# Overflow gathers in the cells and linear layers: index column copied one trip ahead, and the far-row matmul of the kept-cell layers moved within its accumulation group

A Trainium2 kernel in raw Bass, reviewed for correctness before it was run.

## The reference

~~~python
import numpy as np
import jax
import jax.numpy as jnp
def _softmax(x, axis=-1):
    return jax.nn.softmax(x, axis=axis)
def _gelu(x):
    return jax.nn.gelu(x, approximate=True)
def _silu(x):
    return jax.nn.silu(x)
def _sigmoid(x):
    return jax.nn.sigmoid(x)
def _layernorm(x, axis=-1, eps=1e-05):
    m = jnp.mean(x, axis=axis, keepdims=True)
    v = jnp.var(x, axis=axis, keepdims=True)
    return (x - m) / jnp.sqrt(v + eps)
def _scatter_add(tgt, idx, src, axis=0):
    return tgt.at[idx].add(src)
def _segment_sum(src, seg, n):
    return jax.ops.segment_sum(src, seg, n)
kernel_name = 'mk_gnn_preln_d2_gnn_r16_b816f7'
def setup_inputs(seed: int=0):
    np.random.seed(seed)
    _w = jnp.asarray
    def _rec_inputs():
        import jax
        import jax.numpy as jnp
        _gk = jax.random.key(seed)
        x = -0.000202 + 1 * jax.random.normal(jax.random.fold_in(_gk, 1), (6250, 128), jnp.float32)
        _s = jax.random.randint(jax.random.fold_in(_gk, 2), (100000,), 0, 6250, jnp.int32)
        _d = jax.random.randint(jax.random.fold_in(_gk, 3), (100000,), 0, 6250, jnp.int32)
        _loop = jnp.arange(6250, dtype=jnp.int32)
        src = jnp.concatenate([_s, _d, _loop])
        dst = jnp.concatenate([_d, _s, _loop])
        _o = jnp.argsort(dst, stable=True)
        src = src[_o]
        dst = dst[_o]
        return (x, src, dst)
    x, src, dst = _rec_inputs()
    def _L0_gnn_setup():
        import jax, jax.numpy as jnp
        import numpy as np
        N = 3125
        E = 50000
        D = 128
        L = 2
        EPS = 1e-05
        def _layer_norm(y, g, b):
            mu = jnp.mean(y, axis=-1, keepdims=True)
            var = jnp.mean((y - mu) ** 2, axis=-1, keepdims=True)
            return (y - mu) * jax.lax.rsqrt(var + EPS) * g + b
        key = jax.random.key(seed)
        ks = jax.random.split(key, 16)
        x = jax.random.normal(ks[0], (N, D), dtype=jnp.float32)
        edge_index = jax.random.randint(ks[1], (2, E), 0, N, dtype=jnp.int64)
        s = 1.0 / np.sqrt(D)
        s2 = 1.0 / np.sqrt(2 * D)
        return {'x': x, 'edge_index': edge_index, 'W_enc': jax.random.normal(ks[2], (D, D), jnp.float32) * s, 'b_enc': jnp.zeros((D,), jnp.float32), 'msg_W1': jax.random.normal(ks[3], (L, D, 2 * D), jnp.float32) * s2, 'msg_b1': jnp.zeros((L, D), jnp.float32), 'msg_W2': jax.random.normal(ks[4], (L, D, D), jnp.float32) * s, 'msg_b2': jnp.zeros((L, D), jnp.float32), 'upd_W': jax.random.normal(ks[5], (L, D, 2 * D), jnp.float32) * s2, 'upd_b': jnp.zeros((L, D), jnp.float32), 'ln_g': jnp.ones((L, D), jnp.float32), 'ln_b': jnp.zeros((L, D), jnp.float32), 'W_out': jax.random.normal(ks[6], (D, D), jnp.float32) * s, 'b_out': jnp.zeros((D,), jnp.float32)}
    _L0_gnn_all = _L0_gnn_setup()
    _L0_gnn_in = {k: v for k, v in _L0_gnn_all.items() if k in ('W_enc', 'b_enc', 'msg_W1', 'msg_b1', 'msg_W2', 'msg_b2', 'upd_W', 'upd_b', 'ln_g', 'ln_b', 'W_out', 'b_out')}
    del _L0_gnn_all
    def _L1_gnn_setup():
        import jax, jax.numpy as jnp
        import numpy as np
        NUM_LAYERS = 3
        HIDDEN = 128
        N_NODES = 3125
        N_EDGES = 37500
        key = jax.random.key(seed)
        ks = jax.random.split(key, 5)
        x = jax.random.normal(ks[0], (N_NODES, HIDDEN), dtype=jnp.float32)
        edge_index = jax.random.randint(ks[1], (2, N_EDGES), 0, N_NODES, dtype=jnp.int32)
        scale = 1.0 / np.sqrt(HIDDEN)
        Wl = jax.random.uniform(ks[2], (NUM_LAYERS, HIDDEN, HIDDEN), jnp.float32, -scale, scale)
        bl = jnp.zeros((NUM_LAYERS, HIDDEN), dtype=jnp.float32)
        Wr = jax.random.uniform(ks[3], (NUM_LAYERS, HIDDEN, HIDDEN), jnp.float32, -scale, scale)
        return {'x': x, 'edge_index': edge_index, 'Wl': Wl, 'bl': bl, 'Wr': Wr}
    _L1_gnn_all = _L1_gnn_setup()
    _L1_gnn_in = {k: v for k, v in _L1_gnn_all.items() if k in ('Wl', 'bl', 'Wr')}
    del _L1_gnn_all
    return {'x': x, 'src': src, 'dst': dst, 'L0_gnn_W_enc': _L0_gnn_in['W_enc'], 'L0_gnn_b_enc': _L0_gnn_in['b_enc'], 'L0_gnn_msg_W1': _L0_gnn_in['msg_W1'], 'L0_gnn_msg_b1': _L0_gnn_in['msg_b1'], 'L0_gnn_msg_W2': _L0_gnn_in['msg_W2'], 'L0_gnn_msg_b2': _L0_gnn_in['msg_b2'], 'L0_gnn_upd_W': _L0_gnn_in['upd_W'], 'L0_gnn_upd_b': _L0_gnn_in['upd_b'], 'L0_gnn_ln_g': _L0_gnn_in['ln_g'], 'L0_gnn_ln_b': _L0_gnn_in['ln_b'], 'L0_gnn_W_out': _L0_gnn_in['W_out'], 'L0_gnn_b_out': _L0_gnn_in['b_out'], 'L1_gnn_Wl': _L1_gnn_in['Wl'], 'L1_gnn_bl': _L1_gnn_in['bl'], 'L1_gnn_Wr': _L1_gnn_in['Wr']}
def reference(x, src, dst, L0_gnn_W_enc, L0_gnn_b_enc, L0_gnn_msg_W1, L0_gnn_msg_b1, L0_gnn_msg_W2, L0_gnn_msg_b2, L0_gnn_upd_W, L0_gnn_upd_b, L0_gnn_ln_g, L0_gnn_ln_b, L0_gnn_W_out, L0_gnn_b_out, L1_gnn_Wl, L1_gnn_bl, L1_gnn_Wr):
    import jax
    import jax.numpy as jnp
    def _L0_gnn_ref(x, edge_index, W_enc, b_enc, msg_W1, msg_b1, msg_W2, msg_b2, upd_W, upd_b, ln_g, ln_b, W_out, b_out):
        import jax, jax.numpy as jnp
        import numpy as np
        N = 3125
        E = 50000
        D = 128
        L = 2
        EPS = 1e-05
        def _layer_norm(y, g, b):
            mu = jnp.mean(y, axis=-1, keepdims=True)
            var = jnp.mean((y - mu) ** 2, axis=-1, keepdims=True)
            return (y - mu) * jax.lax.rsqrt(var + EPS) * g + b
        h = x @ W_enc.T + b_enc
        row, col = (edge_index[0], edge_index[1])
        n_layers = msg_W1.shape[0]
        for l in range(n_layers):
            m = jnp.concatenate([h[row], h[col]], axis=-1)
            m = jax.nn.relu(m @ msg_W1[l].T + msg_b1[l])
            m = m @ msg_W2[l].T + msg_b2[l]
            agg = jax.ops.segment_sum(m, col, num_segments=h.shape[0])
            upd = jnp.concatenate([h, agg], axis=-1) @ upd_W[l].T + upd_b[l]
            h = _layer_norm(h + upd, ln_g[l], ln_b[l])
        return h @ W_out.T + b_out
    def _L1_gnn_ref(x, edge_index, Wl, bl, Wr):
        import jax, jax.numpy as jnp
        import numpy as np
        NUM_LAYERS = 3
        HIDDEN = 128
        N_NODES = 3125
        N_EDGES = 37500
        src = edge_index[0]
        dst = edge_index[1]
        n = x.shape[0]
        deg = jax.ops.segment_sum(jnp.ones(src.shape[0], dtype=x.dtype), dst, num_segments=n)
        inv_deg = (1.0 / jnp.maximum(deg, 1.0))[:, None]
        h = x
        for i in range(NUM_LAYERS):
            agg = jax.ops.segment_sum(h[src], dst, num_segments=n) * inv_deg
            h = agg @ Wl[i].T + bl[i] + h @ Wr[i].T
            if i < NUM_LAYERS - 1:
                h = jax.nn.relu(h)
        return h
    edge_index = jnp.stack([src, dst])
    h = jnp.maximum(_layernorm(x, axis=-1), 0.0)
    x = x + _L0_gnn_ref(h, edge_index, L0_gnn_W_enc, L0_gnn_b_enc, L0_gnn_msg_W1, L0_gnn_msg_b1, L0_gnn_msg_W2, L0_gnn_msg_b2, L0_gnn_upd_W, L0_gnn_upd_b, L0_gnn_ln_g, L0_gnn_ln_b, L0_gnn_W_out, L0_gnn_b_out)
    h = jnp.maximum(_layernorm(x, axis=-1), 0.0)
    x = x + _L1_gnn_ref(h, edge_index, L1_gnn_Wl, L1_gnn_bl, L1_gnn_Wr)
    return x
_drawn_inputs = setup_inputs
def setup_inputs(seed=0):
    import zlib
    import numpy as np
    out = dict(_drawn_inputs(seed))
    spreads = {'L0_gnn_b_enc': (0.0, 0.1),
     'L0_gnn_msg_b1': (0.0, 0.1),
     'L0_gnn_msg_b2': (0.0, 0.1),
     'L0_gnn_upd_b': (0.0, 0.8),
     'L0_gnn_ln_g': (1.0, 0.2),
     'L0_gnn_ln_b': (0.0, 0.1),
     'L0_gnn_b_out': (0.0, 0.1),
     'L1_gnn_bl': (0.0, 0.1)}
    factors = {}
    for name, (base, spread) in spreads.items():
        noise = np.random.default_rng([zlib.crc32(name.encode()), seed]).standard_normal(out[name].shape)
        drawn = base * np.exp(spread * noise) if base else spread * noise
        out[name] = jnp.asarray(drawn.astype(out[name].dtype))
    for name, factor in factors.items():
        out[name] = (out[name] * factor).astype(out[name].dtype)
    return out
~~~

## The kernel before

This version passed the check below.

Parts that the change does not touch are left out, as marked.

~~~python
from contextlib import ExitStack
import concourse.bass as bass
from concourse import mybir
F32 = mybir.dt.float32
BF16 = mybir.dt.bfloat16
F16 = mybir.dt.float16
I32 = mybir.dt.int32
U8 = mybir.dt.uint8
F32R = mybir.dt.float32r
ALU = mybir.AluOpType
ACT = mybir.ActivationFunctionType
AX = mybir.AxisListType.X
N = 6250
E = 206250
D = 128
P = 125
NT = N // P
ET = E // P
PAIRS = ET // 2
L0 = 2
L1 = 3
EPS = 1e-5
PARTS = 3
ROW = PARTS * D
CP = 2
CROW = CP * D
TOP = 14
LP = 2
STACKED = 96
W = D + 1
CELL = 128
GROUP = 4
PAIRED = NT // 2
BODY = 2 * NT // GROUP
FIRST = [0, NT // GROUP]
LAST = [(NT - 1) // GROUP, BODY - 1]
RING = 5
MARKED = [4, 4, 4, 4, 4, 5]
BATCH = len(MARKED)
MARKS = 3
BEGIN = [sum(MARKED[:n]) for n in range(BATCH + 1)]
KEPT = 25
KEPT_BUFFERS = 4
CHUNKS = 2 * NT // KEPT
WIDE = 112
SAMPLE = 33
RG = 4
RK = 10
COLS = RG * RK
BOTH = 2 * COLS
SORTS = NT // 2
FORE = RK // 2
IDLE_STATS = 40
WIN = 128 * RK
GW = 32
KS = (NT + 3) // 4
HALVES = [list(range(0, 6)), list(range(6, KS))]
SPARE = KS - 1
SPARE_J = 3
BAND = GW // 2
FULL = NT // 4
VISIT = [len(ks) for ks in HALVES]
SLOT = [0, 1, 2, 0, 1, 2, 3]
SPAN = [3, 4]
CELL_RING = 4
LEAD = 8
PAY = 30
KW = 14
TURNED = KS * RG
TURN_TO = 64
FOLD = NT // 4 * 2
MAGIC = 1.5 * 2.0 ** 23
assert ET % SAMPLE == 0 and BODY % RING == 0 and 4 * FULL + 2 == NT and KS == FULL + 1
assert NT * P == N and ET * P == E and NT % 2 == 0 and ET % 2 == 0
ENC, MSG, UPD_H, UPD_M, OUT, LIN_L, LIN_R = 0, 1, 5, 7, 9, 10, 13
NW = 16
CONSTANTS = 31
B_1, B_UPD, B_OUT, B_LIN = 0, 2, 4, 5
NB = 8
C_B2, C_G, C_B, C_ENC = 0, L0, 2 * L0, 3 * L0
NC = 3 * L0 + 1
LOADS = NW + L0 + NC + NB
PB = 5
TB = 10
NB_LOOPS = NT // TB
assert NB_LOOPS * TB == NT and TB % 2 == 0 and TB % PB == 0
DUOS = NT // 2
PER = TB // 2
TURN, MULT, SPLIT, LOW, TABLE = PER + 1, PER + 2, PER + 3, PER + 4, 2 * PER + 3
# ... lines 90 to 107 left out
def build(nc, x, src, dst, W_enc, b_enc, msg_W1, msg_b1, msg_W2, msg_b2, upd_W, upd_b, ln_g, ln_b,
          W_out, b_out, Wl, bl, Wr, out):
    with ExitStack() as ctx:
        def sb(name, shape, dt=F32):
            return ctx.enter_context(nc.sbuf_tensor(name, shape, dt))
        def sem(name):
            return ctx.enter_context(nc.semaphore(name))
        table_dram = [nc.dram_tensor(f"table_{n}", [N, CROW], F16, kind="Internal").ap() for n in "ab"]
        sums_dram = [nc.dram_tensor(f"sums_{u}", [N + P, W], F32, kind="Internal").ap() for u in range(2)]
        rows_dram = nc.dram_tensor("rows_of_h", [N, LP * D], F16, kind="Internal").ap()
        nodes_dram = nc.dram_tensor("nodes_of_h", [N, D], F32, kind="Internal").ap()
        far_dram = nc.dram_tensor("rows_far", [N, CROW], F16, kind="Internal").ap()
        cells_dram = nc.dram_tensor("cells_kept", [PAIRED, 128, 2 * NT * 126], F16, kind="Internal").ap()
        slots_dram = [nc.dram_tensor(f"slots_turned_{n}", [NT + 2, KS, RG * CELL], dt, kind="Internal").ap() for n, dt in (("from", F16), ("to", U8))]
        regroup_dram = nc.dram_tensor("slots_regrouped", [128, 2, RG, NT * KS], BF16, kind="Internal").ap()
        stack_dram = nc.dram_tensor("rows_stacked", [RG * GW, NT, CROW], F16, kind="Internal").ap()
        Hf = sb("Hf", [128, (NT + 1) * D])
        Hs = Hf[0:P, :].rearrange("p (t d) -> p t d", d=D)
        H = Hs[:, 1:NT + 1, :]
        AGGf = sb("AGGf", [128, (NT + 1) * W])
        AGGs = AGGf[0:P, :].rearrange("p (t d) -> p t d", d=W)
        AGG = AGGs[:, 1:NT + 1, :]
# ... lines 130 to 132 left out
        TAB = tabf[0:P, :].bitcast(BF16).rearrange("p (n t c d) -> p n t c d", n=2, t=NT, c=PARTS)
        TABQ = tabf[:, 0:NT * 2 * D].bitcast(F16).rearrange("p (n t e) -> p n t e", n=2, t=NT)
        TABH = tabf[0:P, 0:NT * 2 * D].bitcast(F16).rearrange("p (n t c d) -> p n t c d", n=2, t=NT, c=CP)
        TABL = tabf[0:P, 0:NT * LP * D // 2].bitcast(F16).rearrange("p (t c d) -> p t c d", t=NT, c=LP)
# ... lines 137 to 139 left out
        GSUM = [tabf[0:P, u * NT * D:(u + 1) * NT * D].rearrange("p (t d) -> p t d", d=D) for u in range(2)]
        HT = Hf.rearrange("p (t d) -> p t d", d=D)[:, 1:NT + 1, 0:P]
        X = tabf[0:P, NT * 2 * D:NT * 3 * D].rearrange("p (t d) -> p t d", d=D)
        XT = tabf[:, NT * 2 * D:NT * 3 * D].rearrange("p (t d) -> p t d", d=D)[:, :, 0:P]
# ... lines 144 to 167 left out
        reach = sb("reach", [128, 8, L1])
        reachi = sb("reachi", [128, 2, L1], I32)
        acc = sb("acc", [P, 2, D])
        ones_bf = sb("ones_bf", [128, 128], BF16)
        ident_bf = sb("ident_bf", [128, 128], BF16)
        ident_h = sb("ident_h", [128, 128], F16)
        growth = sb("growth", [128, 3])
        unscale = sb("unscale", [128, L0])
        below_bf = sb("below_bf", [128, 128], BF16)
        col1 = sb("col1", [128, 128], BF16)
        row1 = sb("row1", [128, 1])
        band = sb("band", [128, BOTH], BF16)
        in_band = sb("in_band", [128, 1])
        tilec = sb("tilec", [128, 2, NT + 2])
        junk = sb("junk", [P, 1])
        zrow = sb("zrow", [P, W])
        to_slots = sb("to_slots", [128, RG, NT + 1, KS], BF16)
        row32 = sb("row32", [CP * GW, 1])
        colg = sb("colg", [128, 126], BF16)
        ovidx = sb("ovidx", [128, PAIRED], I32)
        ovto = sb("ovto", [128, NT])
        ovcur = sb("ovcur", [128, 2], I32)
        ovrow = sb("ovrow", [128, LP * D], F16)
        ovone = sb("ovone", [128, 2, 126], F16)
        lo = sb("lo", [1, RG * (NT + 2)])
        loi = sb("loi", [1, RG * (NT + 2)], I32)
        placed = sb("placed", [128, 2])
        missing = sb("missing", [1, 2])
        missingi = sb("missingi", [1, 1], I32)
        arena_words = 11808
        STAGE_USED = 2 * 2 * 128 + 3 * 2 * D + 3 * 2 * 2 * D + 3 * 2 * D
        STAGE_WORDS = PB * 2 * D * 4 + 4 * 128
        arena = sb("arena", [128, arena_words])
        kept_words = KEPT * 126 // 2
        KEPT_AT = 4 * 128
        assert KEPT_AT + KEPT_BUFFERS * kept_words <= arena_words and CHUNKS % KEPT_BUFFERS == 0
        def carver(memory, words):
            at = [0]
# ... lines 206 to 225 left out
        inverse = raised
        scalei = lifted.bitcast(I32)
        carve = carver(arena, STAGE_WORDS)
        hT = carve([128, 2, 2, 128])
# ... lines 230 to 234 left out
        carve = carver(arena, arena_words)
        srci = carve([P, ET], I32)
        dsti = carve([P, ET], I32)
        sidx = carve([P, 2], I32)
        didx = carve([P, 2], I32)
        widx = carve([P, 2], I32)
        dcol = carve([P, 2])
        drep = carve([P, 2, P])
# ... lines 243 to 282 left out
        from_slots = carve([128, RG, NT, KS], BF16)
        ovint = carve([128, RG, PAIRED], I32)
        squares_lin = carve([128, 2 * L1, D])
        bias2_lin = carve([1, 2, D])
        carve = carver(Hf, NT * D)
        dstl = carve([P, ET], I32)
        samp = carve([P, NT])
        carve = carver(AGGf, NT * W)
        less = carve([P, NT, RG * (NT + 2)], BF16)
        carve = carver(arena, arena_words)
        win = carve([128, 2, BOTH], I32)
        node = carve([128, 2, BOTH])
        s_of = carve([128, 2, BOTH])
# ... lines 296 to 308 left out
        quot = carve([128, 2, 3, BOTH])
        first = carve([128, 2, 3, BOTH])
        keep = carve([128, BOTH])
        code = carve([128, BOTH])
# ... lines 313 to 324 left out
        b2rep = carve([D, L0 + 1, P])
        counti = carve([128, 128], I32)
        rowi = carve([128, 1], I32)
        tilei = carve([128, 2, NT + 2], I32)
        junki = carve([P, 1], I32)
        STb = carve([TURNED, 2, 2, CELL], F16)
        STu = carve([128, 2, CELL // 2], F32).bitcast(U8).rearrange("p v (u e) -> p v u e", u=2)[:, :, :, 0:CELL]
        starts_at = carve([128, RG, NT + 2])
        xn = carve([P, 2, D])
        psum = ctx.enter_context(nc.psum_tensor("psum", [128, 8, 512], F32))
# ... lines 335 to 422 left out
        o_ovr = sem("sort_overflow_ranked")
        o_move = sem("sort_slots_regrouped")
        f_pad = sem("cells_spare_table_rows_cleared")
        o_slot = sem("sort_slots_ready")
# ... lines 427 to 444 left out
        f_add = [sem(f"cells_part_added{n}") for n in range(2)]
        f_ovi = sem("cells_overflow_index_copied")
        f_over = sem("cells_overflow_rows_gathered")
        f_far = sem("cells_overflow_rows_ready_for_tiles")
        h_rows = sem("linear_rows_stored")
        l_list = sem("linear_slots_loaded")
        l_ovi = sem("linear_overflow_index_copied")
        l_ovr = sem("linear_overflow_rows_gathered")
        l_ovo = [sem(f"linear_overflow_onehots_ready{u}") for u in range(2)]
        l_ovd = [sem(f"linear_overflow_rows_summed{u}") for u in range(2)]
# ... lines 455 to 523 left out
        def window(eng, at, u, g):
            start = eng.value_load(loi[0:1, at], min_val=0, max_val=E - WIN)
            c = u * COLS + g * RK
            for n, ends in enumerate((src, dst)):
                eng.dma_start(win[:, n, c:c + RK], ends[bass.ds(start, WIN)].rearrange("(p t) -> p t", p=128)).then_inc(o_win, 16)
        def sort_sp(sp, load_weights):
            def windows(at):
# ... lines 531 to 534 left out
            for g in range(RG):
                window(sp, slice(g * (NT + 2), g * (NT + 2) + 1), 0, g)
            for part in range(2):
                sp.wait_ge(o_read, part + 1)
                windows(lambda g, u: slice(g * (NT + 2) + u + 2 * part + 2, g * (NT + 2) + u + 2 * part + 3))
                load_weights(part)
            with sp.Fori(2, SORTS - 1) as i:
                sp.wait_ge(o_read, i + 1)
                windows(lambda g, u: bass.ds(i * 2 + (g * (NT + 2) + u + 2), 1))
            sp.wait_ge(o_flag, 1)
            for n, held in enumerate((from_slots, to_slots)):
                for j in range(RG):
                    sp.dma_start(regroup_dram[:, n, j].rearrange("(g r) e -> r g e", g=RG),
                                 held[j * GW:(j + 1) * GW, :, 0:NT].rearrange("r g t k -> r g (t k)")).then_inc(o_move, 16)
            for g in range(RG):
                sp.dma_start(ovidx[g * GW:(g + 1) * GW], ovint[SPARE_J * GW:(SPARE_J + 1) * GW, g, :]).then_inc(o_move, 16)
        def sort_pool(pool, prepare_weights, scale_weights):
            step = Steps(pool, o_pool)
            def starts(m, v):
                hold(pool, "pool", o_s, m + 1)
                q = [quot[:, v, k, :] for k in range(3)]
                f = [first[:, v, k, :] for k in range(3)]
                a = step.did(pool.tensor_scalar(q[0], s_of[:, v], 0.25, -0.375, ALU.mult, ALU.add))
                step.did(pool.tensor_scalar(f[0], s_of[:, v], float(GW), 1.0, ALU.mult, ALU.add))
                hold(pool, "pool", o_pool, a)
                a = step.did(pool.tensor_scalar(q[1], q[0], MAGIC, None, ALU.add))
                hold(pool, "pool", o_pool, a)
                a = step.did(pool.tensor_scalar(q[2], q[1], MAGIC, None, ALU.subtract))
                hold(pool, "pool", o_pool, a)
                a = step.did(pool.tensor_scalar(f[1], q[2], float(4 * GW), None, ALU.mult))
                hold(pool, "pool", o_pool, a)
# ... lines 566 to 575 left out
        def sort_pe(pe, prepare_weights):
# ... lines 577 to 582 left out
            def ranks(n, u, starting=False):
# ... lines 584 to 591 left out
                for g in range(RG):
                    if g % 2 == 0 and not starting:
                        pe.wait_ge(o_rkc, n * 2 + (g // 2 - 1))
                    bk = psRank[:, g, :].rearrange("p (k c) -> p k c", k=RK)
# ... lines 596 to 762 left out
        def sort_dve(dve, input_step):
# ... lines 764 to 985 left out
            both = ovf.rearrange("p g (q w) -> p g q w", w=2)
            step.did(dve.tensor_tensor(ovint[spare], both[spare, :, :, 0], both[spare, :, :, 1], ALU.add))
            step.last()
            dve.sem_inc(o_flag, 1)
# ... lines 990 to 994 left out
        def group_done(i, k, pos, extra=0):
            return i * BODY + (BODY + k * (PAIRED * BODY + extra) + pos + 1)
        def batch_of(pos):
            return max(n for n in range(BATCH) if BEGIN[n] <= pos)
# ... lines 999 to 1034 left out
        def cells_sp(sp, l):
# ... lines 1036 to 1048 left out
            for w in range(2):
                if w and l == 0:
                    sp.wait_ge(s_h, 1 + NB_LOOPS)
                for half in range(2):
# ... lines 1053 to 1065 left out
            for h in range(2):
                kk = 2 * l + h
                def ask(i, w):
                    for half in range(2):
                        lists(kk, 1 - w, half, bass.ds(i * 2 + (w + 2), 1), i * 4 + part_done(kk, w - 1, half))
                        if half == 0:
                            stack(1 - w, bass.ds(i * 2 + (w + 1), 1), i * 2 + (2 + tiles_before(kk, True) + w))
                def pair(i):
                    for w in range(2):
# ... lines 1075 to 1100 left out
        def linear_factors(pool):
# ... lines 1102 to 1125 left out
            power_of_two(reach[:, 3, :], squared, reach[:, 1, :], reach[:, 2, :])
            a = step.did(pool.tensor_scalar(reach[:, 4, :], reach[:, 3, :].bitcast(I32), -0.5, float((2 * (127 + TOP) + 127) << 22),
                                            ALU.mult, ALU.add))
            hold(pool, "pool", s_factor, a)
            a = step.did(pool.tensor_copy(reachi[:, 0, :], reach[:, 4, :]))
            hold(pool, "pool", s_factor, a)
            power_of_two(reach[:, 5, :], reachi[:, 0, :].bitcast(F32), reach[:, 1, :], reach[:, 2, :])
            a = step.did(pool.tensor_scalar(reach[:, 6, :], reach[:, 5, :].bitcast(I32), -1.0, float(254 << 23), ALU.mult, ALU.add))
            hold(pool, "pool", s_factor, a)
            pool.tensor_copy(reachi[:, 1, :], reach[:, 6, :]).then_inc(s_mean, 1)
            for l in range(L1):
                pool.tensor_scalar(wT[:, LIN_L + l, :], wT[:, LIN_L + l, :], reach[:, 5, l:l + 1], None, ALU.mult).then_inc(s_lin, 1)
        def scaled_means(pool):
            hold(pool, "pool", s_mean, 2)
            for l in range(L1):
                pool.tensor_scalar(invdegs[l][:, 1:NT + 1], invdeg[:], reachi[0:P, 1, l:l + 1].bitcast(F32), None, ALU.mult).then_inc(s_mean, 1)
        def cells_pool(pool, l):
            hold(pool, "pool", m_low, (l + 1) * DUOS)
            hold(pool, "pool", m_self, (l + 1) * DUOS)
            pool.memset(msgs[:, :, :, D:W], 1.0).then_inc(f_one, 1)
            linear_factors(pool) if l == 0 else scaled_means(pool)
            if l == 0:
                hold(pool, "pool", o_move, 48 * RG)
            def far_rows(t):
                pool.tensor_copy(ovcur[:, 0:1], ovidx[:, bass.ds(t, 1)]).then_inc(f_ovi, 1)
                hold(pool, "pool", f_ovi, t + (l * PAIRED + 1))
                pool.indirect_dma_start(ovrows.rearrange("p c d -> p (c d)"), None, far_dram,
                                        bass.IndirectOffsetOnAxis(ap=ovcur[:, 0:1], axis=0)).then_inc(f_over, 16)
            kk = 2 * l + 1
            hold(pool, "pool", f_table, 32 * NB_LOOPS * (l + 1))
            with pool.Fori(0, PAIRED) as i:
                hold(pool, "pool", f_gat, i * (2 * VISIT[1]) + visit_done(-1, kk, VISIT[1] - 1, 2))
                far_rows(i)
                pool.wait_ge(f_over, i * 16 + (l * PAIRED + 1) * 16)
                pool.sem_inc(f_far, 2)
        def cells_pe(pe, l):
            for h in range(2):
                kk = 2 * l + h
                n, ks = VISIT[h], HALVES[h]
                def gather(i, pos):
                    at, tile = pos % n, pos // n
                    if at in (0, 3):
                        pe.wait_ge(f_toN, i * 2 + part_done(kk, tile, part_of(at)))
                    if ks[at] == SPARE:
                        pe.wait_ge(f_far, i + (l * NT + tile + 1))
                    b, k = SLOT[at], ks[at]
                    part = part_of(at)
                    for g in range(RG):
                        here = (at - 3 * part) * RG * CELL + g * CELL
                        for p in range(CP):
                            for j in range(RG):
                                q = j * GW
                                s = 4 * k + j
                                if s < NT:
                                    fr, rows = toN[part][:, here + q:here + q + GW], TABH[:, 0, s, p, :]
                                elif j == SPARE_J:
                                    fr, rows = ident_h[:, g * GW:(g + 1) * GW], ovrows[:, p, :]
                                else:
                                    continue
                                pe.matmul(psCell[b][q:q + GW, g * D:(g + 1) * D], fr, rows, start=g == 0 and p == 0, stop=False,
                                          tile_position=(0, q), skip_group_check=True)
                        for j in range(RG):
                            q = j * GW
                            m = pe.matmul(psCell[b][q:q + GW, g * D:(g + 1) * D], toB[part][:, here + q:here + q + GW], cur[:, part, g, :],
                                          start=g == 0 and 4 * k + j >= NT and j != SPARE_J, stop=True,
                                          tile_position=(0, q), skip_group_check=True)
                    m.then_inc(f_gat, 1)
                def scatter(i, pos):
                    pe.wait_ge(f_msg, visit_done(i, kk, pos))
                    half = part_of(pos)
                    first = pos in (0, 3)
                    if first:
                        pe.wait_ge(f_toE, i * 2 + marks_done(kk, 0, half))
                    for g in range(RG):
                        q = g * GW
                        m = pe.matmul(psA[half][q:q + GW, 0:W], toE[half][:, pos - 3 * half, g, :], msgs[:, SLOT[pos], g, 0:W], start=first,
                                      stop=pos == part_end(kk, half), tile_position=(0, q), skip_group_check=True)
                    m.then_inc(f_sca, 1)
# ... lines 1204 to 1236 left out
        def cells_dve(dve, l):
            for h in range(2):
# ... lines 1239 to 1249 left out
                def by_slot(i, w, tile, half):
                    count = positions(kk, half)
                    grid = [128, count, RG, GW]
                    at = slice(w + tile, w + tile + 1) if isinstance(i, int) else bass.ds(i * 2 + (w + tile), 1)
                    k0 = HALVES[h][3 * half]
                    dve.wait_ge(f_sca, i * (2 * n) + visit_done(w + tile - 1, kk, part_end(kk, half)))
# ... lines 1256 to 1269 left out
                with dve.Fori(0, NT // 2) as i:
                    for w in range(2):
                        by_node(i, w, 0, 1)
                        sums(1, bass.ds(i * 2 + w, 1), i * (2 * n) + visit_done(w - 1, kk, n - 1), i * 2 + (kk * NT + w + 1))
                        by_slot(i, w, 0, 1)
                        by_node(i, w, 1, 0)
                        sums(0, bass.ds(i * 2 + (w + 1), 1), i * (2 * n) + visit_done(w, kk, 2), i * 2 + (kk * (NT + 1) + w + 2))
                        by_slot(i, w, 1, 0)
                sums(1, slice(NT, NT + 1), visit_done(NT - 1, kk, n - 1), (kk + 1) * NT + 1)
# ... lines 1279 to 1281 left out
        def kept_chunk(i, l, c):
            return i * CHUNKS + ((l - 1) * PAIRED * CHUNKS + c)
        def linear_sp(sp, l):
            if l == 0:
                with sp.Fori(0, PAIRED) as i:
                    for pos in range(BODY):
                        sp.wait_ge(l_Cc, group_done(i, 0, pos))
                        sp.dma_start(cells_dram[bass.ds(i, 1), :, pos * GROUP * 126:(pos + 1) * GROUP * 126].rearrange("o p e -> (o p) e"),
                                     cells[:, pos % RING].rearrange("p c e -> p (c e)")).then_inc(l_keep[pos % RING], 16)
                for kept_slot in l_keep:
                    sp.wait_ge(kept_slot, 16 + 16 * (PAIRED * BODY // RING))
                return
            if l == 1:
                sp.wait_ge(p_done, NT + 1)
            def loads(i):
                for c in range(CHUNKS):
                    sp.wait_ge(l_chunk, kept_chunk(i, l, c) + 1)
                    sp.dma_start(kept[c % KEPT_BUFFERS], cells_dram[bass.ds(i, 1), :, c * KEPT * 126:(c + 1) * KEPT * 126]
                                 .rearrange("o p e -> (o p) e")).then_inc(l_load[c % KEPT_BUFFERS], 16)
            if l < L1 - 1:
                with sp.Fori(0, PAIRED) as i:
                    loads(i)
                return
            for b in range(NB_LOOPS):
                with sp.Fori(b * PER, (b + 1) * PER) as i:
                    loads(i)
                if b:
                    sp.wait_ge(p_done, (NT + 1) * l + 1 + TB * b)
                    store_result(sp, slice((b - 1) * TB, b * TB))
        def linear_pool(pool, l):
            def own_slots(tile, u):
                at = u * NT
                for a in range(2):
                    pool.tensor_copy(curS2[:, at:at + 4 * FULL, a, :].rearrange("p (k j) e -> p k j e", j=RG),
                                     regroup[:, a, :, tile, 0:FULL].rearrange("p j o k -> p k j o").to_broadcast([128, FULL, RG, 2]))
                    o = pool.tensor_copy(curS2[:, at + 4 * FULL:at + NT, a, :], regroup[:, a, 0:2, tile, FULL].to_broadcast([128, 2, 2]))
                o.then_inc(l_own, 1)
            def far_rows(i):
                hold(pool, "pool", l_ovd[1], i + (l * PAIRED + 1))
                pool.tensor_copy(ovcur[:, 0:1], ovidx[:, bass.ds(i, 1)]).then_inc(l_ovi, 1)
                hold(pool, "pool", l_ovi, i + (l * PAIRED + 1))
                pool.indirect_dma_start(ovrow[:], None, rows_dram, bass.IndirectOffsetOnAxis(ap=ovcur[:, 0:1], axis=0)
                                        ).then_inc(l_ovr, 16)
            if l == 0:
                pool.memset(cells[:], 0.0).then_inc(l_clear, 1)
                hold(pool, "pool", l_clear, 1)
                hold(pool, "pool", l_list, 16)
                pool.memset(regroup[:, :, :, NT, :], 0.0).then_inc(l_clear, 1)
                hold(pool, "pool", l_clear, 2)
                pool.tensor_copy(ovto[:], regroup[:, 1, SPARE_J, 0:NT, SPARE]).then_inc(l_clear, 1)
                hold(pool, "pool", s_tab, (l + 1) * NB_LOOPS)
                own_slots(slice(0, 1), 0)
            hold(pool, "pool", h_rows, 32 * NB_LOOPS * (l + 1))
            with pool.Fori(0, PAIRED) as i:
                far_rows(i)
                if l == 0:
                    hold(pool, "pool", l_from, marked(i, -1))
                    own_slots(bass.ds(i * 2 + 1, 1), 1)
                    hold(pool, "pool", l_from, marked(i, batch_of(LAST[0])))
                    own_slots(bass.ds(i * 2 + 2, 1), 0)
        def linear_pe(pe, l):
            def count(i, pos):
                b = pos % BODY % RING
                n = batch_of(pos % BODY)
                if pos % BODY == BEGIN[n]:
                    pe.wait_ge(l_from, marked(i, n + BATCH * (pos // BODY)))
                pe.wait_ge(l_Cc, before_it(i, l, pos, RING))
                for c in range(GROUP):
                    at = (pos % BODY - BEGIN[n]) * GROUP + c
                    m = pe.matmul(psMsg[b][0:P, c * P:(c + 1) * P], oneE[:, n % MARKS, at, 0, 0:P], oneE[:, n % MARKS, at, 1, 0:P],
                                  start=True, stop=True, skip_group_check=True)
                m.then_inc(l_C, 1)
            def far_total(i, u):
                pe.wait_ge(l_ovr, i * 16 + 16 * (l * PAIRED + 1))
                pe.wait_ge(l_ovo[u], i + (l * PAIRED + 1))
                pe.matmul(psA[u][0:P, 0:LP * D], ovone[:, u, 0:P], ovrow[:], start=False, stop=False, skip_group_check=True).then_inc(l_ovd[u], 1)
            def total(i, pos):
                pe.wait_ge(l_Cc, group_done(i, 0, pos))
                for u in range(2):
                    if pos == LAST[u]:
                        far_total(i, u)
                for u in range(2):
                    if pos == FIRST[u]:
                        pe.wait_ge(l_agg, i * 2 + (l * (NT + 1) + u + 2))
                for c in range(GROUP):
                    u, t = cell(pos, c)
                    m = pe.matmul(psA[u][0:P, 0:LP * D], cells[0:P, pos % RING, c, 0:P], TABL[:, t].rearrange("p c d -> p (c d)"),
                                  start=t == 0, stop=t == NT - 1, skip_group_check=True)
                m.then_inc(l_sum, 1)
            def total_kept(i, c):
                rounds = CHUNKS // KEPT_BUFFERS
                pe.wait_ge(l_load[c % KEPT_BUFFERS], i * (16 * rounds) + (16 * ((l - 1) * PAIRED * rounds + c // KEPT_BUFFERS + 1)))
                u, first = divmod(c * KEPT, NT)
                if first == 0:
                    pe.wait_ge(l_agg, i * 2 + (l * (NT + 1) + u + 2))
                if first + KEPT == NT:
                    far_total(i, u)
                for k in range(KEPT):
                    m = pe.matmul(psA[u][0:P, 0:LP * D], kept[c % KEPT_BUFFERS][0:P, k * 126:k * 126 + P],
                                  TABL[:, first + k].rearrange("p c d -> p (c d)"),
                                  start=first + k == 0, stop=first + k == NT - 1, skip_group_check=True)
                m.then_inc(l_chunk, 1)
            if l:
                pe.wait_ge(s_tab, (l + 1) * NB_LOOPS)
                with pe.Fori(0, PAIRED) as i:
                    for c in range(CHUNKS):
                        total_kept(i, c)
                return
            for pos in range(2):
                count(0, pos)
            with pe.Fori(0, PAIRED) as i:
                for pos in range(BODY):
                    count(i, pos + 2)
                    total(i, pos)
        def linear_act(act, l):
            if l:
                return
            act.wait_ge(l_clear, 2)
            with act.Fori(0, PAIRED) as i:
                for pos in range(BODY):
                    act.wait_ge(l_C, group_done(i, l, pos, 2))
# ... lines 1403 to 1406 left out
        def counts_dve(dve, l):
# ... lines 1408 to 1416 left out
            def far_onehots(i, u):
                hold(dve, "dve", l_ovd[u], i + (l * PAIRED + 1))
                dve.tensor_scalar(ovone[:, u, :], colg[:], ovto[:, bass.ds(i * 2 + u, 1)], None, ALU.is_equal).then_inc(l_ovo[u], 1)
            def finish(i, at, u):
                hold(dve, "dve", l_agg, i * 2 + (l * (NT + 1) + (2 if u == 0 else 1) + 2))
# ... lines 1422 to 1438 left out
            if l:
                with dve.Fori(0, PAIRED) as i:
                    far_onehots(i, 0)
                    sums_kept(i, bass.ds(i * 2, 1), 1, -1)
                    far_onehots(i, 1)
                    sums_kept(i, bass.ds(i * 2 + 1, 1), 0, CHUNKS // 2 - 1)
                sums_kept(PAIRED, slice(NT, NT + 1), 1, -1)
                dve.wait_ge(p_done, (NT + 1) * (l + 1))
                dve.sem_inc(s_agg, 1)
                return
            dve.wait_ge(l_clear, 3)
            dve.wait_ge(s_mean, 2 + L1)
            with dve.Fori(0, PAIRED) as i:
                for n in range(BATCH):
                    onehots(i, n)
# ... lines 1454 to 1456 left out
                    if n == 2:
                        sums(i, bass.ds(i * 2, 1), 1, -1)
                    if n == batch_of(LAST[0]) + 2:
                        sums(i, bass.ds(i * 2 + 1, 1), 0, LAST[0])
            onehots(PAIRED, 0)
            sums(PAIRED, slice(NT, NT + 1), 1, -1)
            dve.wait_ge(p_done, (NT + 1) * (l + 1))
            dve.sem_inc(s_agg, 1)
# ... lines 1465 to 1489 left out
        def general_pool(pool, k):
# ... lines 1491 to 1499 left out
            with pool.Fori(0, PAIRS) as i:
                hold(pool, "pool", g_msg, i * 2 + done)
                hold(pool, "pool", g_widx, i * 2 + done)
                for u in range(2):
                    pool.tensor_copy(sidx[:, u:u + 1], srci[:, bass.ds(i * 2 + u, 1)])
                    pool.tensor_copy(didx[:, u:u + 1], dsti[:, bass.ds(i * 2 + u, 1)]).then_inc(g_idx, 1)
                hold(pool, "pool", g_idx, i * 2 + done)
                for u in range(2):
                    if k >= L0:
                        pool.indirect_dma_start(part[:, u, 0, :], None, nodes_dram, bass.IndirectOffsetOnAxis(ap=sidx[:, u:u + 1], axis=0)
                                                ).then_inc(rows_got(k)[u], 16)
                        continue
                    for n in range(tables):
                        pool.indirect_dma_start(rows[:, u, n].rearrange("p c d -> p (c d)"), None, table_dram[n],
                                                bass.IndirectOffsetOnAxis(ap=(sidx, didx)[n][:, u:u + 1], axis=0)
                                                ).then_inc(rows_got(k)[u], 16)
                for u in range(2):
                    hold(pool, "pool", g_cp, i * 2 + (u + 1 + done))
                    hold(pool, "pool", g_add[k // 2][u], i * 16 + added(k))
                    pool.indirect_dma_start(sums_dram[u], bass.IndirectOffsetOnAxis(ap=widx[:, u:u + 1], axis=0),
                                            msum[:, u, :], None, compute_op=ALU.add).then_inc(g_add[k // 2][u], 16)
        def general_pe(pe, k):
# ... lines 1522 to 1634 left out
        def first_act(act):
            act.wait_ge(o_move, 48 * RG)
            act.wait_ge(s_h, 1 + NB_LOOPS)
            for p in range(MULT, DUOS + SPLIT):
# ... lines 1639 to 1940 left out
        def _(sp):
# ... lines 1942 to 1969 left out
            for fr, to in rows_of_x(x, X):
                sp.dma_start(to, fr).then_inc(s_x, 16)
            sp.wait_ge(o_move, 48 * RG)
            sp.dma_start(regroup[:, :, :, 0:NT, :].rearrange("p a j t k -> p (a j) (t k)"), regroup_dram.rearrange("p a j e -> p (a j) e")
                         ).then_inc(l_list, 16)
# ... lines 1975 to 1980 left out
        def _(pool):
# ... lines 1982 to 2013 left out
            pool.tensor_copy(ident_bf[:], ident[:]).then_inc(s_pset, 1)
            pool.wait_ge(s_pset, CONSTANTS)
            pool.sem_inc(s_const, 1)
            for empty in (g_msg, g_widx, g_same, g_cp, g_sum, l_agg):
                pool.sem_inc(empty, 2)
            for empty in (l_from, l_C, l_Cc, l_sum):
                pool.sem_inc(empty, BODY)
            for empty in (f_toN, f_toE, f_gat, f_msg, f_sca):
                pool.sem_inc(empty, LEAD)
            for empty in f_add + l_ovd + f_cur[1:]:
                pool.sem_inc(empty, 1)
            pool.sem_inc(o_store[1], 32)
            for stored in l_keep:
                pool.sem_inc(stored, 16)
            pool.sem_inc(l_chunk, KEPT_BUFFERS)
            pool.memset(to_slots[:, :, NT, :], 0.0).then_inc(f_pad, 1)
            hold(pool, "pool", f_pad, 1)
            pool.memset(selfs[:, 0:1], 0.0).then_inc(f_pad, 1)
            hold(pool, "pool", f_pad, 2)
            pool.memset(tabf[P // 32 * 32:128, NT * D:NT * 2 * D], 0.0).then_inc(f_pad, 1)
            hold(pool, "pool", f_pad, 3)
            def prepare_weights():
                hold(pool, "pool", s_w, 16 * LOADS)
                for l, c in enumerate([C_B2 + l for l in range(L0)] + [C_ENC]):
                    pool.tensor_scalar(b2rep[:, l, :], ones[:, 0:P], cols[:, c:c + 1], None, ALU.mult).then_inc(s_b2, 1)
                hold(pool, "pool", s_wTc, NW)
                for l in range(L0):
                    pool.tensor_tensor(wT[:, UPD_H + l, :], wT[:, UPD_H + l, :], ident[:], ALU.add).then_inc(s_pset, 1)
                pool.tensor_copy(abias[:, 1, 1, :], bias[:, B_1 + 1, :])
                hold(pool, "pool", s_wTc, NW + 2 * L0 + 4)
                pool.tensor_tensor(abias[:, 0, 1, :], abias[:, 0, 1, :], bias[:, B_1, :], ALU.add).then_inc(s_pset, 1)
                pool.tensor_tensor(bias[:, B_UPD, :], bias[:, B_UPD, :], cupd[:], ALU.add).then_inc(s_pset, 1)
                hold(pool, "pool", s_pset, CONSTANTS + L0 + 2)
            def scale_weights():
# ... lines 2048 to 2065 left out
                hold(pool, "pool", s_power, 3)
                pool.tensor_scalar(inverse, power.bitcast(I32), -1.0, float((254 + TOP) << 23), ALU.mult, ALU.add).then_inc(s_power, 1)
                hold(pool, "pool", s_power, 4)
                pool.tensor_copy(scalei, inverse).then_inc(s_power, 1)
# ... lines 2070 to 2163 left out
_INS = ["x", "src", "dst", "L0_gnn_W_enc", "L0_gnn_b_enc", "L0_gnn_msg_W1", "L0_gnn_msg_b1", "L0_gnn_msg_W2",
        "L0_gnn_msg_b2", "L0_gnn_upd_W", "L0_gnn_upd_b", "L0_gnn_ln_g", "L0_gnn_ln_b", "L0_gnn_W_out",
        "L0_gnn_b_out", "L1_gnn_Wl", "L1_gnn_bl", "L1_gnn_Wr"]
def kernel(**inputs):
# ... lines 2168 to 2172 left out
    for name in _INS:
        a = np.ascontiguousarray(inputs[name])
        arrays[f"in_{name}"] = a
        args.append(nc.dram_tensor(f"in_{name}", a.shape, mybir.dt.from_np(a.dtype), kind="ExternalInput").ap())
    args.append(nc.dram_tensor("out_0", (N, D), F32, kind="ExternalOutput").ap())
# ... lines 2178 to 2180 left out
~~~

## The change

Each overflow gather needs its index column copied from `ovidx` to `ovcur` first, and that copy and its wait stood on the path between one gather's release and the next. The copy is now made for the next trip as soon as the current gather has finished reading `ovcur`, so the next gather can be issued as soon as its destination is free. `ovidx` gets a zeroed spare column, so the copy after the last trip has something to read. In the kept-cell layers the second tile's far-row matmul runs right after the first matmul of its group, which frees `ovrow` for the next gather about one chunk earlier.

~~~diff
--- before.py
+++ after.py
@@ -183,9 +183,9 @@
         zrow = sb("zrow", [P, W])
         to_slots = sb("to_slots", [128, RG, NT + 1, KS], BF16)
         row32 = sb("row32", [CP * GW, 1])
         colg = sb("colg", [128, 126], BF16)
-        ovidx = sb("ovidx", [128, PAIRED], I32)
+        ovidx = sb("ovidx", [128, PAIRED + 1], I32)
         ovto = sb("ovto", [128, NT])
         ovcur = sb("ovcur", [128, 2], I32)
         ovrow = sb("ovrow", [128, LP * D], F16)
         ovone = sb("ovone", [128, 2, 126], F16)
@@ -546,9 +546,9 @@
                 for j in range(RG):
                     sp.dma_start(regroup_dram[:, n, j].rearrange("(g r) e -> r g e", g=RG),
                                  held[j * GW:(j + 1) * GW, :, 0:NT].rearrange("r g t k -> r g (t k)")).then_inc(o_move, 16)
             for g in range(RG):
-                sp.dma_start(ovidx[g * GW:(g + 1) * GW], ovint[SPARE_J * GW:(SPARE_J + 1) * GW, g, :]).then_inc(o_move, 16)
+                sp.dma_start(ovidx[g * GW:(g + 1) * GW, 0:PAIRED], ovint[SPARE_J * GW:(SPARE_J + 1) * GW, g, :]).then_inc(o_move, 16)
         def sort_pool(pool, prepare_weights, scale_weights):
             step = Steps(pool, o_pool)
             def starts(m, v):
                 hold(pool, "pool", o_s, m + 1)
@@ -1145,20 +1145,24 @@
             pool.memset(msgs[:, :, :, D:W], 1.0).then_inc(f_one, 1)
             linear_factors(pool) if l == 0 else scaled_means(pool)
             if l == 0:
                 hold(pool, "pool", o_move, 48 * RG)
+            def next_index(t):
+                at = slice(t, t + 1) if isinstance(t, int) else bass.ds(t, 1)
+                pool.tensor_copy(ovcur[:, 0:1], ovidx[:, at]).then_inc(f_ovi, 1)
             def far_rows(t):
-                pool.tensor_copy(ovcur[:, 0:1], ovidx[:, bass.ds(t, 1)]).then_inc(f_ovi, 1)
-                hold(pool, "pool", f_ovi, t + (l * PAIRED + 1))
+                hold(pool, "pool", f_ovi, t + (l * (PAIRED + 1) + 1))
                 pool.indirect_dma_start(ovrows.rearrange("p c d -> p (c d)"), None, far_dram,
                                         bass.IndirectOffsetOnAxis(ap=ovcur[:, 0:1], axis=0)).then_inc(f_over, 16)
             kk = 2 * l + 1
+            next_index(0)
             hold(pool, "pool", f_table, 32 * NB_LOOPS * (l + 1))
             with pool.Fori(0, PAIRED) as i:
                 hold(pool, "pool", f_gat, i * (2 * VISIT[1]) + visit_done(-1, kk, VISIT[1] - 1, 2))
                 far_rows(i)
                 pool.wait_ge(f_over, i * 16 + (l * PAIRED + 1) * 16)
                 pool.sem_inc(f_far, 2)
+                next_index(i + 1)
         def cells_pe(pe, l):
             for h in range(2):
                 kk = 2 * l + h
                 n, ks = VISIT[h], HALVES[h]
@@ -1315,12 +1319,14 @@
                     pool.tensor_copy(curS2[:, at:at + 4 * FULL, a, :].rearrange("p (k j) e -> p k j e", j=RG),
                                      regroup[:, a, :, tile, 0:FULL].rearrange("p j o k -> p k j o").to_broadcast([128, FULL, RG, 2]))
                     o = pool.tensor_copy(curS2[:, at + 4 * FULL:at + NT, a, :], regroup[:, a, 0:2, tile, FULL].to_broadcast([128, 2, 2]))
                 o.then_inc(l_own, 1)
+            def next_index(i):
+                at = slice(i, i + 1) if isinstance(i, int) else bass.ds(i, 1)
+                pool.tensor_copy(ovcur[:, 0:1], ovidx[:, at]).then_inc(l_ovi, 1)
             def far_rows(i):
+                hold(pool, "pool", l_ovi, i + (l * (PAIRED + 1) + 1))
                 hold(pool, "pool", l_ovd[1], i + (l * PAIRED + 1))
-                pool.tensor_copy(ovcur[:, 0:1], ovidx[:, bass.ds(i, 1)]).then_inc(l_ovi, 1)
-                hold(pool, "pool", l_ovi, i + (l * PAIRED + 1))
                 pool.indirect_dma_start(ovrow[:], None, rows_dram, bass.IndirectOffsetOnAxis(ap=ovcur[:, 0:1], axis=0)
                                         ).then_inc(l_ovr, 16)
             if l == 0:
                 pool.memset(cells[:], 0.0).then_inc(l_clear, 1)
@@ -1330,16 +1336,19 @@
                 hold(pool, "pool", l_clear, 2)
                 pool.tensor_copy(ovto[:], regroup[:, 1, SPARE_J, 0:NT, SPARE]).then_inc(l_clear, 1)
                 hold(pool, "pool", s_tab, (l + 1) * NB_LOOPS)
                 own_slots(slice(0, 1), 0)
+            next_index(0)
             hold(pool, "pool", h_rows, 32 * NB_LOOPS * (l + 1))
             with pool.Fori(0, PAIRED) as i:
                 far_rows(i)
                 if l == 0:
                     hold(pool, "pool", l_from, marked(i, -1))
                     own_slots(bass.ds(i * 2 + 1, 1), 1)
                     hold(pool, "pool", l_from, marked(i, batch_of(LAST[0])))
                     own_slots(bass.ds(i * 2 + 2, 1), 0)
+                hold(pool, "pool", l_ovr, i * 16 + 16 * (l * PAIRED + 1))
+                next_index(i + 1)
         def linear_pe(pe, l):
             def count(i, pos):
                 b = pos % BODY % RING
                 n = batch_of(pos % BODY)
@@ -1373,11 +1382,13 @@
                 pe.wait_ge(l_load[c % KEPT_BUFFERS], i * (16 * rounds) + (16 * ((l - 1) * PAIRED * rounds + c // KEPT_BUFFERS + 1)))
                 u, first = divmod(c * KEPT, NT)
                 if first == 0:
                     pe.wait_ge(l_agg, i * 2 + (l * (NT + 1) + u + 2))
-                if first + KEPT == NT:
+                if u == 0 and first + KEPT == NT:
                     far_total(i, u)
                 for k in range(KEPT):
+                    if u == 1 and first + k == 1:
+                        far_total(i, u)
                     m = pe.matmul(psA[u][0:P, 0:LP * D], kept[c % KEPT_BUFFERS][0:P, k * 126:k * 126 + P],
                                   TABL[:, first + k].rearrange("p c d -> p (c d)"),
                                   start=first + k == 0, stop=first + k == NT - 1, skip_group_check=True)
                 m.then_inc(l_chunk, 1)
@@ -2025,8 +2036,9 @@
             pool.sem_inc(o_store[1], 32)
             for stored in l_keep:
                 pool.sem_inc(stored, 16)
             pool.sem_inc(l_chunk, KEPT_BUFFERS)
+            pool.memset(ovidx[:, PAIRED:PAIRED + 1], 0)
             pool.memset(to_slots[:, :, NT, :], 0.0).then_inc(f_pad, 1)
             hold(pool, "pool", f_pad, 1)
             pool.memset(selfs[:, 0:1], 0.0).then_inc(f_pad, 1)
             hold(pool, "pool", f_pad, 2)
~~~

## The check

The check is the build for the chip, then a run in the instruction-level simulator with its race detector on. The run must end, and the outputs must be finite and agree with the reference within bounds. The ways it can end:

A. it passes
B. a data race: two accesses to the same memory (SBUF, PSUM or DRAM) that nothing orders, a PSUM bank conflict among them
C. a semaphore race: a wait that different increments can meet, or an increment or clear that is not ordered with a wait and can change what the wait sees
D. deadlock or hang: instructions wait on each other for ever, whether the build finds the cycle, the simulator stops, or the run times out
E. NaN or inf turns up in an output or on the way
F. wrong values: finite, but they differ from the reference by more than the check allows
G. a read of memory that was never written or still holds another tile's data, or an access out of bounds
H. the build refuses the kernel: no space, an operand or instruction that the hardware rules do not allow, or a check of the builder such as low-precision accumulation
I. the chip stops the program with an error

## The review, before the run

**`ovcur` reuse.** Pool writes it in `next_index`, and the indirect DMA reads it.
- Cells: `pool.wait_ge(f_over, i * 16 + (l * PAIRED + 1) * 16)` comes before `next_index(i + 1)`. The gather has fully completed before its index is overwritten.
- Linear: the new `hold(pool, "pool", l_ovr, i * 16 + 16 * (l * PAIRED + 1))` does the same. Each trip adds 16, so trip i of layer l reaches exactly 16(25l + i + 1).

**Index counts.** A layer now makes 1 + 25 = 26 copies. At trip i, 26l + 1 + i copies have been issued, and both `far_rows` wait for `i + l * (PAIRED + 1) + 1`. That is the copy for this trip, and no later copy can be issued before the wait. Layers meet at 26 and 52 with no drift.

**Spare column.** The last trip has i + 1 = 25, and `ovidx` now has 26 columns, so the read is in bounds. The DMA destination was narrowed to `0:PAIRED`, so shapes match and the bytes are disjoint from the memset. No gather uses the value; the next `next_index(0)` replaces it.

**The memset without an increment.** `pool.memset(ovidx[:, PAIRED:PAIRED + 1], 0)` signals nothing itself. The next Pool instruction increments `f_pad`, and Pool holds on `f_pad` ≥ 1 at once. `own_slots` already relies on a later increment of the same engine to cover earlier copies. Each Q7 core also reads only partitions that it wrote.

**Dead write at layer ends.** This place deserves the least trust. After linear layer 0, `next_index(25)` can be followed by layer 1's `next_index(0)`. Both write `ovcur[:, 0:1]` from Pool with no wait between them. No read lies between, both cover the same partitions, and the Trainium skill's GPSIMD Engine Reference gives each core its own partitions and its own order of instructions. The later hold on `l_ovi` needs both increments. Only a detector that counts an in-order write after write on one engine would object.

**First index read.** In cells layer 0, `next_index(0)` follows `hold(pool, "pool", o_move, 48 * RG)`. The increments are 2·4·16 + 4·16 = 192 = 48·4. Moving it ahead of `f_table` or `h_rows` is harmless, since it does not touch the DRAM rows.

**PSUM group of `psA[1]`.** With NT = 50 and KEPT = 25 there are four chunks; c = 2 and 3 belong to u = 1. `if u == 1 and first + k == 1` is true once per trip, at c = 2, k = 1. The k = 0 matmul with `start=True` has already cleared the written bits and written the columns, so `far_total` with `start=False` adds. The Trainium skill's PSUM page gives this rule. For u = 0 it stays at c = 1. DVE drains after c = 3's `l_chunk`, which covers the far matmul in PE order.

**Deadlock through the earlier far matmul.** PE at c = 2 waits `l_agg` ≥ 2i + l·51 + 3, which is DVE's `sums_kept(i, 2i, 1, -1)`. It then waits `l_ovo[1]`, which is `far_onehots(i, 1)`, the next call on DVE. That call needs only `far_total(i - 1, 1)`. DVE asks for chunk c = 1 after that, and PE has already issued it. Pool's gather i also needs only `far_total(i - 1, 1)`, with `l_ovd` preset to 1 for trip 0. There is no cycle.

**`ovrow` and `ovone`.** `far_total(i, 0)` at c = 1 precedes `far_total(i, 1)` at c = 2 on PE. `l_ovd[1]` therefore still releases `ovrow` after both reads. `ovone[:, u]` keeps its own `l_ovd[u]` hold.

**Other checks.**
- In linear layer 0, the `l_ovr` hold at the end of a trip waits on a gather issued at its start, so no engine is blocked in a ring.
- `m.then_inc(l_chunk, 1)` still takes the chunk's last matmul, because `far_total` does not rebind `m`.
- `bass.ds(i + 1, 1)` has the same form as existing affine indices.
- The larger tile costs 4 bytes per partition.
- Only the fp32 summation order changes.

Chances: A 0.82, B 0.07, C 0.02, D 0.03, E 0.01, F 0.02, G 0.01, H 0.02, I 0.00.

Forecast: A.

## The result

The version failed with a data race.

~~~text
RaceCondition: Single-core race (core 0)
WRITE(ovcur) without proper synchronization with prior op WRITE(ovcur) which is Pool instruction #834, but this WRITE is only synchronized with Pool instructions through #829.
Prior Instruction I-3064 :  PL TensorCopy out=[dt.int32@ovcur_set:[[2, 128], [1, 1]]] in=[dt.int32@ovidx_set:R[Pool_tmp_3067][[26, 128], [1, 1]]]  update:S[linear_overflow_index_copied]++1
Current Instruction I-3162 :  PL TensorCopy out=[dt.int32@ovcur_set:[[2, 128], [1, 1]]] in=[dt.int32@ovidx_set:[[26, 128], [1, 1]]]  update:S[linear_overflow_index_copied]++1
~~~

## The repair

A later version passed the same check. Against the failing version:

~~~diff
--- before.py
+++ after.py
@@ -1148,18 +1148,20 @@
                 hold(pool, "pool", o_move, 48 * RG)
             def next_index(t):
                 at = slice(t, t + 1) if isinstance(t, int) else bass.ds(t, 1)
                 pool.tensor_copy(ovcur[:, 0:1], ovidx[:, at]).then_inc(f_ovi, 1)
             def far_rows(t):
                 hold(pool, "pool", f_ovi, t + (l * (PAIRED + 1) + 1))
                 pool.indirect_dma_start(ovrows.rearrange("p c d -> p (c d)"), None, far_dram,
                                         bass.IndirectOffsetOnAxis(ap=ovcur[:, 0:1], axis=0)).then_inc(f_over, 16)
             kk = 2 * l + 1
+            if l:
+                hold(pool, "pool", f_ovi, l * (PAIRED + 1))
             next_index(0)
             hold(pool, "pool", f_table, 32 * NB_LOOPS * (l + 1))
             with pool.Fori(0, PAIRED) as i:
                 hold(pool, "pool", f_gat, i * (2 * VISIT[1]) + visit_done(-1, kk, VISIT[1] - 1, 2))
                 far_rows(i)
                 pool.wait_ge(f_over, i * 16 + (l * PAIRED + 1) * 16)
                 pool.sem_inc(f_far, 2)
                 next_index(i + 1)
         def cells_pe(pe, l):
@@ -1331,18 +1333,19 @@
             if l == 0:
                 pool.memset(cells[:], 0.0).then_inc(l_clear, 1)
                 hold(pool, "pool", l_clear, 1)
                 hold(pool, "pool", l_list, 16)
                 pool.memset(regroup[:, :, :, NT, :], 0.0).then_inc(l_clear, 1)
                 hold(pool, "pool", l_clear, 2)
                 pool.tensor_copy(ovto[:], regroup[:, 1, SPARE_J, 0:NT, SPARE]).then_inc(l_clear, 1)
                 hold(pool, "pool", s_tab, (l + 1) * NB_LOOPS)
                 own_slots(slice(0, 1), 0)
+            hold(pool, "pool", l_ovi if l else f_ovi, (l if l else L0) * (PAIRED + 1))
             next_index(0)
             hold(pool, "pool", h_rows, 32 * NB_LOOPS * (l + 1))
             with pool.Fori(0, PAIRED) as i:
                 far_rows(i)
                 if l == 0:
                     hold(pool, "pool", l_from, marked(i, -1))
                     own_slots(bass.ds(i * 2 + 1, 1), 1)
                     hold(pool, "pool", l_from, marked(i, batch_of(LAST[0])))
                     own_slots(bass.ds(i * 2 + 2, 1), 0)
~~~

## Which parts matter

Each of these was run through the same check:

- only the part of the repair at lines 1157 to 1157 (from `next_index(0)`) of the failing version: failed with a data race, as before
- only the part of the repair at lines 1340 to 1340 (from `next_index(0)`) of the failing version: passed the check

## Why

**The pair.** Both instructions in the message are Pool copies into `ovcur` that increment `linear_overflow_index_copied`. They therefore come from `next_index` in `linear_pool`.

The prior write reads `ovidx` at a register offset, so it is `next_index(i + 1)` inside the `Fori`. The current write reads it at a fixed offset, so it is `next_index(0)` ahead of a later linear layer's loop. The current write cannot be layer 0's, because no linear-layer copy comes before that one.

**Why nothing orders them.** In each trip Pool runs `far_rows(i)`, then `hold(pool, "pool", l_ovr, i * 16 + 16 * (l * PAIRED + 1))`, then `next_index(i + 1)`. The `l_ovr` wait tells Pool that the gather has finished. It says nothing of the copy issued after it.

Within the loop, the next trip's `far_rows` waits on `l_ovi` for exactly that copy. `PAIRED` is 25, so the last trip has i = 24 and issues `next_index(25)`, and no next trip follows to wait for it.

With l ≥ 1 the whole `if l == 0:` block is skipped and `next_index(0)` comes first. The `h_rows` hold and the `l_ovi` hold in `far_rows` both come after it. At the end of layer 0, 26 copies have been issued. Layer 1's first `far_rows` waits for 27, but by then the second write has been issued. That wait protects the gather's read and does not order the two writes.

The message says the same: Pool was known to be complete only through #829, while the earlier write was #834.

**What the change removed.** Before the change each linear copy stood after `hold(pool, "pool", l_ovd[1], i + (l * PAIRED + 1))`. At l = 1, i = 0 that waits for 26, which is one preset plus layer 0's 25 far matmuls of the second tile. Those depend on the gathers, and each gather on its copy. The change placed `next_index(0)` ahead of that wait and added a last copy that no gather uses.

**The repair.** The deciding line is `hold(pool, "pool", l_ovi if l else f_ovi, (l if l else L0) * (PAIRED + 1))`. It waits for 26 at l = 1 and 52 at l = 2, which are the totals after the preceding layer's last copy. Run alone it passed. It is a real wait on the earlier write's own increment, so it orders the pair and does not merely hide it from the checker.

Its l = 0 arm waits for `f_ovi` ≥ 52. The reported pair does not involve it, and it was not run apart from the other arm. In layer 0 the `l_clear` holds on later Pool memsets already stand between the cells copies and `next_index(0)`.

The cells line, `hold(pool, "pool", f_ovi, l * (PAIRED + 1))`, failed as before when run alone, and the check passes without it. It has nothing to do with this failure. The spare column, its memset, the narrowed DMA and the moved `far_total` all stand unchanged in the passing version.

**Not settled.** What orders the corresponding pair between the two cells layers is not visible, though the check accepts it without the added hold.

## On a chip

Probably only the checker objects: both copies run on Pool over the same 128 partitions, and the GPSIMD Engine Reference of the Trainium skill has each core keep its own 16 partitions and start an instruction only after its share of the one before. If the order were ever reversed, `ovcur` would keep the spare column's zeros and the first gather would fetch row 0. No chip run is shown.

## The review in hindsight

The review found the kind of pair that was reported. Under "Dead write at layer ends" it named `next_index(25)` followed by layer 1's `next_index(0)` "with no wait between them", called it the place deserving the least trust, and then chose A with 0.07 on B.

The step that went wrong is "Only a detector that counts an in-order write after write on one engine would object." It assumed without checking that the check's detector does not count such a pair. A chip argument about core order was used to close a question about the detector.

"The later hold on `l_ovi` needs both increments" is true, but that hold comes after the second write and so orders the gather's read, not the two writes.

The code gave a warning. The old copy stood behind the `l_ovd[1]` hold on every trip, and the new in-loop copies are ordered by `far_rows`' `l_ovi` hold. At the edge between linear layers the shown code has no wait on the last copy before `next_index(0)`. The shown Pool code also puts a `hold` between its own dependent instructions in many places, as in the `starts` chain on `o_pool`.

## What to carry to other kernels

When a copy is moved one trip ahead, check both ends of the loop: the copy issued at the end of the last trip has no next trip to wait for it, and the first copy of the next loop may overwrite the same buffer. The race detector here reported two Pool writes to the same bytes because no wait covered the first, although no gather uses the first value. A wait placed after the second write orders later readers, not the two writes. Check that a wait ahead of the prologue copy covers the earlier write, for example one on that write's own count.
